# A change to a kernel

A Trainium2 kernel in Tile. Each change is traced through the code before it is run; then its result is given, and at the end why.

## The inputs

From the reference program:

~~~python
kernel_name = 'mk_conv_attn_hybrid_d2_conv_nchw128_f0ea8f'
~~~

The reference program's inputs, by name, type and shape:

~~~text
x: float32 [4, 128, 64, 64]
L0_conv_w_off: float32 [18, 128, 3, 3]
L0_conv_b_off: float32 [18]
L0_conv_w_mask: float32 [9, 128, 3, 3]
L0_conv_b_mask: float32 [9]
L0_conv_weight: float32 [128, 128, 3, 3]
L0_conv_bias: float32 [128]
L1_attn_rx_theta: float32 [8]
L1_attn_ry_theta: float32 [8]
L1_attn_w_comb: float32 [128, 128]
L1_attn_b_comb: float32 [128]
L1_attn_w1: float32 [512, 8]
L1_attn_b1: float32 [512]
L1_attn_w2: float32 [128, 512]
L1_attn_b2: float32 [128]
L1_attn_g1: float32 [128]
L1_attn_beta1: float32 [128]
L1_attn_g2: float32 [128]
L1_attn_beta2: float32 [128]
L1_ffn_router_w: float32 [128, 8]
L1_ffn_router_b: float32 [8]
L1_ffn_expert_w: float32 [8, 128, 128]
L1_ffn_expert_b: float32 [8, 128]
~~~

## The kernel

This version passes the check below. Parts that the changes do not touch are left out, as marked.

~~~python
import math
from contextlib import ExitStack
import concourse.bass as bass
import concourse.tile as tile
from concourse import mybir
from concourse.masks import make_identity
from concourse._compat import with_exitstack
F32 = mybir.dt.float32
I32 = mybir.dt.int32
F32R = mybir.dt.float32r
AF = mybir.ActivationFunctionType
ALU = mybir.AluOpType
# ... lines 13 to 18 stand in the diff
C = 128
HH = 64
WW = 64
NPOS = HH * WW
NBLK = NPOS // P
CH = 512
NCH = NPOS // CH
KK = 9
HEADS = 16
HD = 8
NGRP = 4
FFN = 512
NE = 8
TW = WW + 3
LO = -2.0
HI = HH + 0.5
ROUND = 12582912.0
LAG = 2
# ... lines 37 to 43 stand in the diff
QR = HEADS * QW + 24
PI2_A = 6.28125
PI2_B = 2.0 * math.pi - PI2_A
SIN = (-0.1666666596354223, 0.00833324210801853, -0.00019822735835019672, 2.6347445557912756e-06)
class Beside:
    STEP = 1.82
    RATE = 0.44
    LATE = 0.50
    def __init__(self):
        self.now = self.credit = self.dve = self.pool = self.bank = 0.0
# ... lines 54 to 59 stand in the diff
            self.queue.append(job)
            self._sort()
    def _sort(self):
        self.queue.sort(key=lambda j: (j["rank"], j["late"]))
    def _next(self, job):
        job["need"] = next(job["gen"], None)
        return job["need"] is not None
    def _run(self, job):
        pe, dve, lat, hold, _ = job["need"]
        end = self.now
        if pe:
            end = self.now + 0.45 + pe
# ... lines 72 to 75 left out
        if pe and hold is not None:
            self.bank = end
            self.lock = job if hold else None
        job["ready"] = end + lat if lat >= 0.0 and (pe or lat) else self.now
        self.floor = 0.0
        if not self._next(job):
            self.queue.remove(job)
        job["ready"] = max(job["ready"], self.floor)
    def _fits(self, job, backlog):
        pe, dve, lat, hold, after = job["need"]
        if max(job["ready"], after) > self.now + 0.3:
            return False
        if (dve or not pe) and self.dve - self.now > backlog:
            return False
        return not pe or hold is None or not (
            self.lock not in (None, job) or (self.lock is None and self.bank > self.now + 0.4)
# ... lines 92 to 97 stand in the diff
                job = next(
                    (j for j in self.queue
                     if (j["need"][0] > 0) == fills and self._fits(j, limit)), None
                )
                if job is None or (fills and self.credit - job["need"][0] < -self.LATE):
                    break
                self._run(job)
    def rank(self, name, rank):
        for j in self.queue:
            if j["name"] == name:
                j["rank"] = rank
        self._sort()
# ... lines 110 to 121 stand in the diff
        return self.pool + 6.0
    def powered(self):
        self.pool = max(self.pool, self.dve + 0.2) + 1.1
# ... lines 125 to 130 stand in the diff
            job = left[0] if left[0]["need"][3] is None else self.lock or left[0]
            self._run(job)
FREE = -1.0
def need(pe=0.0, dve=0.0, lat=0.0, hold=False, after=0.0):
    return pe, dve, lat, hold, after
def ve(n, ops=1):
    return ops * (0.17 + n / 960.0)
MM256 = 0.44
MM128 = 0.23
def tr(n):
    return 0.13 + 0.115 * n
# ... lines 142 to 164 left out
):
    nc = tc.nc
    NB = x.shape[0]
    xf = x.rearrange("b c h w -> b c (h w)")
    of = out.rearrange("b c h w -> b c (h w)")
    cpool = ctx.enter_context(tc.tile_pool(name="const", bufs=1))
    big = ctx.enter_context(tc.tile_pool(name="big", bufs=1))
    work = ctx.enter_context(tc.tile_pool(name="work", bufs=2))
    dram = ctx.enter_context(tc.tile_pool(name="table", bufs=1, space=DRAM))
# ... lines 174 to 176 left out
    beside = Beside()
    prepared = {}
    progress = {}
    featuring = []
    alone = []
    def misc(name):
        if alone:
            return ps_s.tile([P, 2, 512], F32, tag="sc", name=name)[:, 0, :]
        return ps_m.tile([P, 512], F32, tag="misc", name=name)
    def by_columns(dst, lhsT, rhs, start, stop):
        for c in range(0, P, 32):
            nc.tensor.matmul(
                dst[c : c + 32], lhsT=lhsT[:, c : c + 32], rhs=rhs, start=start, stop=stop
            )
    ident = cpool.tile([P, P], F32, name="ident")
    make_identity(nc, ident)
    expo = cpool.tile([P, 4], F32, name="expo")
# ... lines 194 to 210 left out
    grid_sb = load(grid, [P, NBLK, 18], "grid_sb")
    wconv_sb = load(wconv, [P, KK, C], "wconv_sb")
    bconv_sb = load(bconv.rearrange("o c -> c o"), [P, 1], "bconv_sb")
    rx_sb = load_bc(rx, HD, "rx_sb")
    ry_sb = load_bc(ry, HD, "ry_sb")
    wcomb_sb = load(wcomb, [P, C], "wcomb_sb")
    b1_sb = load(b1, [P, FFN // P], "b1_sb")
    w2_sb = load(w2, [P, FFN // P, C], "w2_sb")
    vec_sb = cpool.tile([P, 6, C], F32, name="vec_sb")
    for i in range(6):
        nc.scalar.dma_start(out=vec_sb[:, i, :], in_=vecs[i : i + 1, :].to_broadcast([P, C]))
# ... lines 222 to 225 left out
    rb_sb = load_bc(rb, NE, "rb_sb")
    ew_sb = load(ew, [P, NE, C], "ew_sb")
    eb_sb = load(eb, [NE, C], "eb_sb")
    w1_4 = work.tile([32, FFN], F32, tag="f2", name="w1_4", bufs=NF2)
    for i in range(4):
        nc.scalar.dma_start(out=w1_4[HD * i : HD * (i + 1), :], in_=w1)
# ... lines 232 to 245 stand in the diff
    def cosine(dst, a, n, r, cost):
        nc.vector.tensor_scalar(n, a, 1.0 / (2.0 * math.pi), ROUND, ALU.mult, ALU.add)
        nc.vector.tensor_scalar(n, n, ROUND, None, ALU.subtract)
        yield need(dve=2 * cost)
        for part in (PI2_A, PI2_B):
            nc.vector.scalar_tensor_tensor(a, n, -part, a, ALU.mult, ALU.add)
        yield need(dve=3 * cost)
        nc.vector.tensor_scalar(n, a, -1.0, -math.pi / 2.0, ALU.mult, ALU.add)
        nc.vector.scalar_tensor_tensor(a, a, -math.pi / 2.0, n, ALU.add, ALU.max)
        yield need(dve=2 * cost)
        nc.vector.tensor_tensor(n, a, a, ALU.mult)
        nc.vector.tensor_scalar(r, n, -SIN[-1], None, ALU.mult)
        yield need(dve=(len(SIN) - 1) * cost)
        for c in SIN[-2::-1]:
            nc.vector.scalar_tensor_tensor(r, r, -c, n, ALU.add, ALU.mult)
        yield need(dve=cost)
        nc.vector.scalar_tensor_tensor(dst, r, -1.0, a, ALU.add, ALU.mult)
# ... lines 263 to 275 stand in the diff
        t = big.tile([P, 4, QR], F32, name=f"fx{i}")
        nc.gpsimd.memset(t, 0.0)
        h = t[:, :, : HEADS * QW].rearrange("p j (h d) -> p j h d", d=QW)
# ... lines 279 to 294 stand in the diff
        ]
    x2d = parked([P, 4, C], "x2d", NB)
    fqd = parked([NGRP, P, 4, QG + 24], "fqd")
    kTd = parked([P * NGRP, CH], "kTd")
    qTd = parked([P * NGRP, CH], "qTd")
# ... lines 300 to 305 stand in the diff
    ]
    def group_norm(b, xc, got):
        st = work.tile([P, 8, 6], F32, tag="gn_st", name=f"gn_st{b}")
        for i in range(8):
            yield need(dve=ve(512))
            nc.vector.bn_stats(st[:, i, :], xc[:, 512 * i : 512 * (i + 1)])
        yield need(dve=0.3, lat=0.3)
        mv = work.tile([P, 2], F32, tag="gn_mv", name=f"gn_mv{b}")
        nc.vector.bn_aggr(mv, st)
        yield need(pe=0.31, dve=0.4, lat=0.3)
        pm = misc(f"gn_pm{b}")
# ... lines 317 to 320 left out
        nc.vector.tensor_tensor(d, mv[:, 0:1], mg, ALU.subtract)
        nc.vector.scalar_tensor_tensor(d, d, d, mv[:, 1:2], ALU.mult, ALU.add)
        yield need(pe=0.31, dve=0.2, lat=0.2)
        pv = misc(f"gn_pv{b}")
# ... lines 325 to 327 left out
        got.extend((mg, rs))
    def corner_table(b, xc, mg, rs, tab):
        tv = tab.rearrange("(y x) (k c) -> y x k c", x=TW, c=C)
        for ch in range(NBLK // 8):
            yield need(dve=ve(1024), lat=0.3)
            part = xc[:, 1024 * ch : 1024 * (ch + 1)]
            nc.vector.tensor_scalar(part, part, mg, rs, ALU.subtract, ALU.mult)
            tok = work.tile([P, 3, 4 * C], F32, tag="v", name=f"tok{b}_{ch}", bufs=NV)
            tok = tok.rearrange("p k (q c) -> p (k q) c", c=C)[:, :8]
            for i in range(0, 8, 4):
                yield need(pe=tr(4), dve=ve(512), lat=FREE)
                pt = misc(f"tok_ps{b}_{ch}_{i}")
                for n in range(4):
                    j = 8 * ch + i + n
                    nc.tensor.transpose(
                        pt[:, C * n : C * (n + 1)], xc[:, P * j : P * (j + 1)], ident
                    )
# ... lines 345 to 358 stand in the diff
        for half in range(2):
            blk = slice(HB * half, HB * (half + 1))
            def temp(name, n):
                return work.tile([P, HB, n], F32, tag="p2", name=f"{name}{b}_{half}", bufs=NP2)
            for n, k in enumerate((4, 0, 1, 2, 3, 5, 6, 7, 8)):
                for top in range(0, 8, 4):
                    last = n == KK - 1 and top == 4
                    yield need(pe=MM256, dve=ve(512) if last else 0.0, lat=0.2 if last else FREE, hold=not last)
                    if n == 0 and top == 0:
                        po = misc(f"om_ps{b}_{half}")
                        p3 = po.rearrange("p (h w) -> p h w", w=WW)
                    dy, dx = k // 3 - 1, k % 3 - 1
                    for c in range(4):
                        r0 = 32 * half + 8 * c
                        ra, rb_ = max(r0 + top, -dy), min(r0 + top + 4, HH - dy)
                        ca, cb = max(0, -dx), min(WW, WW - dx)
                        nc.tensor.matmul(
# ... lines 376 to 378 left out
                            start=(n == 0 and top == 0), stop=last,
                        )
            oc = work.tile([P, 512], F32, tag="p2", name=f"oc{b}_{half}", bufs=NP2)
# ... lines 382 to 384 left out
            pt = misc(f"oc_ps{b}_{half}")
# ... lines 386 to 402 left out
            nc.vector.tensor_scalar(fl, fl, ROUND, None, ALU.subtract)
            nc.vector.tensor_tensor(up, fl, p, ALU.is_gt)
            yield need(dve=ve(288, 2))
            nc.vector.tensor_tensor(fl, fl, up, ALU.subtract)
            nc.vector.tensor_tensor(p, p, fl, ALU.subtract)
# ... lines 408 to 412 left out
            nc.vector.tensor_scalar(
                ix, of_axis(fl, 0), float(TW), 2.0 * TW + 2.0, ALU.mult, ALU.add
# ... lines 415 to 417 left out
            nc.vector.tensor_scalar(up, p, -1.0, 1.0, ALU.mult, ALU.add)
            for dy in range(2):
                yield need(dve=ve(144, 3), lat=0.2)
                nc.vector.tensor_tensor(ix, of_axis(p if dy else up, 0), mk, ALU.mult)
                for dx in range(2):
                    nc.vector.tensor_tensor(
                        wt[:, blk, :, 2 * dy + dx], ix, of_axis(p if dx else up, 1), ALU.mult
# ... lines 425 to 432 stand in the diff
                nc.gpsimd.indirect_dma_start(
                    out=v[:, k, :], out_offset=None, in_=tab,
# ... lines 435 to 441 stand in the diff
            nc.vector.tensor_tensor(v4, v4, w12[:, :, None].to_broadcast([P, 12, C]), ALU.mult)
# ... lines 443 to 499 stand in the diff
            if i % 2 == 0:
                yield need(dve=2 * (ve(128) + 0.15))
            st = work.tile([P, 6], F32, tag=f"{tag}_st", name=f"{tag}_st", bufs=4)
            nc.vector.bn_stats(st, src[:, i, :])
            nc.vector.bn_aggr(mv[:, i, :], st)
        yield need(dve=0.2, lat=0.2)
        nc.vector.tensor_copy(mean, mv[:, :, 0])
        rsqrt(rstd, mv[:, :, 1], 1e-5, 4, f"{tag}_t")
    def normalized(dst, src, mean, rstd):
        for i in range(4):
            nc.vector.tensor_scalar(
                dst[:, i, :], src[:, i, :], mean[:, i : i + 1], rstd[:, i : i + 1],
                ALU.subtract, ALU.mult,
            )
    def features(b, ch, x2, mean, rstd):
        yield from layer_norm_stats(x2, mean, rstd, "lt")
        def temp(name, shape=(P, 4 * C), dt=F32):
            return work.tile(list(shape), dt, tag="p2", name=f"{name}{b}_{ch}", bufs=NP2)
        fx, f4 = fxs[ch % NFX]
# ... lines 519 to 525 stand in the diff
        nc.vector.tensor_tensor(a8, x8, rx_sb[:, None, :].to_broadcast([P, 64, HD]), ALU.add)
        yield from cosine(a, a, n, r, ve(512))
        c8 = a.rearrange("p (j h d) -> p j h d", j=4, d=HD)
        q8 = n.rearrange("p (j h d) -> p j h d", j=4, d=HD)
        yield need(dve=ve(64, 7))
        nc.vector.tensor_tensor(q8[:, :, :, 0], c8[:, :, :, 1], c8[:, :, :, 2], ALU.mult)
        for d in range(3, HD):
            nc.vector.tensor_tensor(q8[:, :, :, 0], q8[:, :, :, 0], c8[:, :, :, d], ALU.mult)
        yield need(dve=ve(64, 7), lat=0.2)
# ... lines 535 to 543 stand in the diff
            nc.tensor.transpose(pt[:, P * i : P * (i + 1)], n[:, P * i : P * (i + 1)], ident)
# ... lines 545 to 556 stand in the diff
        xs = big.tile([P, KK, CH], F32, tag="xs", name=f"xc{b}")
        xc = xs.rearrange("p k n -> p (k n)")[:, :NPOS]
        for i in range(4):
            nc.sync.dma_start(
# ... lines 561 to 566 stand in the diff
        yield from corner_table(b, xc, *got, tab)
# ... lines 568 to 573 stand in the diff
    def temp2(name, shape=(P, 4, C)):
        return work.tile(list(shape), F32, tag="f2", name=name, bufs=NF2)
    def transposed(src, tag, got):
        yield need(pe=tr(4), dve=ve(512), lat=0.2)
        pt = misc(f"{tag}_ps")
        for i in range(4):
            nc.tensor.transpose(pt[:, P * i : P * (i + 1)], src[:, i, :], ident)
        t = temp2(f"{tag}T", (P, 512))
        nc.vector.tensor_copy(t, pt)
        got.append(t)
    def attention_out(b, ch, r, aT, a4):
        yield need(dve=ve(512))
        nc.vector.tensor_tensor(r, r, bc4(b_comb), ALU.add)
        yield need(dve=ve(512), lat=0.2)
        nc.vector.tensor_tensor(aT, aT, a4.rearrange("p i c -> p (i c)"), ALU.mult)
        for i in range(4):
            if i % 2 == 0:
                yield need(pe=2 * MM128, dve=ve(512) if i else 0.0, lat=0.0 if i else FREE, hold=not i)
            if i == 0:
                po = misc(f"ao_ps{b}_{ch}")
            by_columns(
# ... lines 595 to 600 left out
        yield need(dve=ve(128, 4))
        normalized(a4, r, m, rs)
        yield need(dve=ve(512, 2), lat=0.2)
        nc.vector.tensor_tensor(a4, a4, bc4(g1), ALU.mult)
        nc.vector.tensor_tensor(a4, a4, bc4(beta1), ALU.add)
    def feed_forward(b, ch, x4, a4):
# ... lines 607 to 610 left out
        yield need(dve=3 * ve(32))
# ... lines 612 to 614 left out
        yield need(dve=ve(32, 4), lat=0.2)
# ... lines 616 to 619 left out
        yield need(pe=tr(4), dve=ve(512), lat=0.2)
# ... lines 621 to 635 left out
        yield need(dve=ve(512))
        nc.vector.tensor_tensor(a4, a4, bc4(b2), ALU.add)
        for i in range(4):
            for f in range(FFN // P):
                if f % 2 == 0:
                    last = i == 3 and f == 2
# ... lines 642 to 652 left out
        yield need(dve=ve(128, 4))
        normalized(a4, a4, m, rs)
        yield need(dve=ve(512, 2))
        nc.vector.tensor_tensor(a4, a4, bc4(g2), ALU.mult)
        nc.vector.tensor_tensor(a4, a4, bc4(beta2), ALU.add)
        yield need(dve=ve(512))
        nc.vector.tensor_tensor(x4, x4, a4, ALU.add)
    def experts(b, ch, x4):
# ... lines 661 to 663 left out
        yield need(dve=ve(128, 4), lat=0.2)
        u = temp2(f"u{b}_{ch}")
        normalized(u, x4, m, rs)
        got = []
# ... lines 668 to 676 left out
        yield need(pe=MM128, dve=ve(128), lat=0.2)
# ... lines 678 to 685 left out
        yield need(pe=tr(1), dve=ve(32, 3), lat=2.0)
        pt = misc(f"lt_ps{b}_{ch}")
# ... lines 688 to 708 left out
        yield need(dve=ve(32, 3), lat=0.2)
# ... lines 710 to 712 left out
        yield need(pe=tr(4), dve=ve(512), lat=0.2)
# ... lines 714 to 728 left out
        for i in range(4):
            ws = [temp2(f"eo{b}_{ch}_{i}_{hf}") for hf in range(2)]
            for hf in range(2):
                for part in range(2):
                    yield need(pe=MM256, dve=ve(512) if part else 0.0, lat=FREE, hold=not part)
                    if part == 0:
                        pe = misc(f"e_ps{b}_{ch}_{i}_{hf}")
                    e0 = 4 * hf + 2 * part
                    by_columns(
                        pe[:, 256 * part : 256 * (part + 1)], uT[:, P * i : P * (i + 1)],
                        ew_sb[:, e0 : e0 + 2, :].rearrange("p e c -> p (e c)"), True, True,
                    )
                nc.vector.tensor_tensor(
                    ws[hf], pe.rearrange("p (e c) -> p e c", c=C),
                    gt[:, i, 4 * hf : 4 * (hf + 1), None].to_broadcast([P, 4, C]), ALU.mult,
                )
            yield need(dve=ve(512))
            w = ws[0]
            nc.vector.tensor_tensor(w, w, ws[1], ALU.add)
            yield need(dve=ve(256) + ve(128, 2), lat=0.2)
            nc.vector.tensor_tensor(w[:, :2, :], w[:, :2, :], w[:, 2:4, :], ALU.add)
            nc.vector.tensor_tensor(w[:, 0, :], w[:, 0, :], w[:, 1, :], ALU.add)
# ... lines 751 to 757 stand in the diff
        rows = atd[b][ch].rearrange("g (h d) n -> (g h) d n", d=32)
        aT = temp2(f"aT{b}_{ch}", (P, CH))
        nc.sync.dma_start(out=aT, in_=rows[:, :HD])
        rd = work.tile([P, CH // HD], F32, tag="rd", name=f"rd{b}_{ch}")
        nc.sync.dma_start(out=rd, in_=rows[:, HD].rearrange("h (q n) -> h q n", q=HD))
# ... lines 763 to 787 stand in the diff
        st = work.tile([P, 4, 4, P], F32, tag="st", name=f"st{run}_{t}", bufs=1)
        beside.dve = max(beside.dve, beside.now + 0.9)
        for pr in range(2):
            nc.vector.transpose(
                out=st[:, :, 2 * pr : 2 * pr + 2, :].rearrange("p o h (q j) -> p o (h q) j", j=32),
                in_=es[pr].rearrange("p h (q o i) -> p o (h q) i", o=4, i=32),
# ... lines 794 to 810 stand in the diff
        for kt in range(4):
            e, landed = fetched.pop((run, kt))
            for half in range(2):
                yield need(pe=MM256, hold=None, after=landed)
                for t in (2 * half, 2 * half + 1):
                    for h in range(4):
                        nc.tensor.matmul(
                            acc[32 * h : 32 * (h + 1), P * kt : P * (kt + 1)],
                            lhsT=qf[:, t, QW * h : QW * h + 32],
                            rhs=e[:, :, h, 32 * t : 32 * (t + 1)],
                            start=False, stop=False,
                        )
# ... lines 823 to 828 stand in the diff
        active.append(True)
        while done:
            yield from finish(*done.pop(0))
        active.pop()
    def load_keys(b, g, c):
        k = work.tile([P, CH], F32R, tag="kT", name=f"kT{b}_{g}_{c}", bufs=NKT)
        nc.sync.dma_start(out=k.bitcast(F32), in_=kTd[b % 2][c][P * g : P * (g + 1)])
        q = work.tile([P, 4, QG + 24], F32, tag="qf", name=f"qf{b}_{g}_{c}", bufs=NKT)
        nc.sync.dma_start(out=q, in_=fqd[b % 2][c][g])
        keys[b, g, c] = (k, q)
    def load_queries(run):
        b, g, sc = runs[run][:3]
        if run not in queries and (b, sc) in prepared:
            q = work.tile([P, CH], F32R, tag="qT", name=f"qT{run}", bufs=3)
            nc.sync.dma_start(out=q.bitcast(F32), in_=qTd[b % 2][sc][P * g : P * (g + 1)])
            queries[run] = q
    def scores(run, t):
        b, g = runs[run][:2]
        ps = [
            ps_s.tile([P, 2, 512], F32, tag="sc", name=f"sc{run}_{t}_{pr}") for pr in range(2)
# ... lines 849 to 865 left out
        b, g, _, ts, _ = runs[run]
# ... lines 867 to 876 left out
    runs = []
    gives, takes = set(), {}
    for c in range(NCH):
        last = c == NCH - 1
        for sc in range(c):
            runs.append((0, 0, sc, range(4 * c, 4 * c + 4), LAST if last else MORE))
        runs.append((0, 0, c, range(4 * c + 4), WHOLE if last else FIRST))
    for b in range(NB):
        if b < NB - 1:
            order = [
                (g, sc) for i in range(0, NCH, 2) for g in range(NGRP) for sc in (i, i + 1)
            ]
        else:
            order = [(g, sc) for sc in range(NCH) for g in range(NGRP)]
        for g, sc in order:
            if (b, g) == (0, 0):
                continue
            taken = every[4 * sc - 4 : 4 * sc] if sc - 1 in SHARE[b] else ()
            shared = every[4 * sc + 4 : 4 * sc + 8] if sc in SHARE[b] else ()
            ts = [t for t in every if t not in taken and t not in shared]
            for i, t in enumerate(shared):
                ts.insert(3 + 7 * i, t)
                gives.add((len(runs), t))
            if taken:
                takes[len(runs)] = sc - 1
            runs.append((b, g, sc, ts, WHOLE))
    steps = [(run, t) for run, r in enumerate(runs) for t in r[3]]
    ends = [0]
    for r in runs:
# ... lines 906 to 916 stand in the diff
        if (b, g) == (0, 0):
            for c in (sc, t // 4):
                if prepared.get((b, c), beside.now + 1.0) > beside.now:
                    return False
                if (b, g, c) not in keys:
                    load_keys(b, g, c)
        load_queries(run)
        return True
    def left(run, c):
        ts = runs[run][3]
        used = [i for i, t in enumerate(ts) if t // 4 == c]
        return used[-1] if used else len(ts) - 6
    es = []
# ... lines 930 to 936 stand in the diff
                issued += 1
            elif issued <= n:
                if beside.has("prepare"):
# ... lines 940 to 945 stand in the diff
            following = runs[run + 1] if run + 1 < len(runs) else None
            at = n - ends[run]
            streaming = (b, g) == (0, 0)
            for m in (n, n + 1):
                if m < issued and steps[m] in gives:
                    gives.remove(steps[m])
# ... lines 952 to 956 left out
            if b + 1 < NB:
                share = (n - begun) / (of_batch[b] - 80 - begun)
                beside.rank("prepare", 2 if progress.get(b + 1, 0.0) > share else 0.5)
            beside.step(backlog)
            if issued <= n + LAG and issued < len(steps) and at_hand(issued):
                continue
            if t == ts[0]:
                acc = ps_a.tile([P, 512], F32, tag="acc", name=f"acc{run}")
                if not beside.has("prepare") and b + 1 < NB and (b + 1, 0) not in prepared:
                    beside.rate = beside.RATE
                    begun = n
                    beside.add("prepare", prepare(b + 1), 2)
            if following:
                if following[0] != b and at == 0:
                    beside.drain("prepare")
# ... lines 972 to 978 stand in the diff
                    fetch(run + 1, 1)
            if at == len(ts) - 1:
                beside.drain("turned")
            context(acc, run, t, es.pop(0))
            n += 1
            if at == 0 and run in takes:
                beside.add("turned", from_turned(run, acc), -1)
            if at < len(ts) - 1:
                continue
            beside.dve = max(beside.dve, beside.now + 1.9) + ve(512)
            if kind == FIRST:
                parts[sc] = temp2(f"part{sc}", (P, 512))
                nc.vector.tensor_copy(parts[sc], acc)
            elif kind == MORE:
                nc.vector.tensor_tensor(parts[sc], parts[sc], acc, ALU.add)
            else:
                cu = work.tile([P, 512], F32, tag="cu", name=f"cu{run}")
                if kind == LAST:
                    nc.vector.tensor_tensor(cu, parts.pop(sc), acc, ALU.add)
# ... lines 998 to 1005 stand in the diff
        return np.asarray(i[name])
    def taps(w):
        return w.transpose(1, 2, 3, 0).reshape(C, KK, -1)
    def row(name):
        return a(name).reshape(1, -1)
    pos = np.arange(NPOS)
    tap = np.arange(KK)
    gy = (pos // WW - 1)[:, None] + (tap // 3)[None, :]
    gx = (pos % WW - 1)[:, None] + (tap % 3)[None, :]
    grid = np.stack([gy, gx], -1).reshape(NBLK, P, 18).transpose(1, 0, 2).astype(np.float32)
    ch = np.arange(C)
# ... lines 1017 to 1044 left out
def kernel(**inputs):
# ... lines 1046 to 1051 left out
    for name, t in host_layout(inputs).items():
        arrays[f"in_{name}_dram"] = t
        args.append(
            nc.dram_tensor(
# ... lines 1056 to 1059 left out
    args.append(nc.dram_tensor("out_0_dram", shape, F32, kind="ExternalOutput").ap())
# ... lines 1061 to 1064 left out
~~~

## The check

Each version is built for the chip and then run in the instruction-level simulator with its race detector on. The run must end, and the outputs must be finite and agree with the reference within bounds. A version can fail by a data race, a semaphore race, a deadlock, NaN or inf, wrong values, a read of memory that it has not written, or a refusal by the build. The simulator fills memory that was never written with NaN and refuses most reads of bytes that still belong to an earlier tile. Tile gives a tile its slot at its first write; tiles of one tag take their slots in the order in which the code first writes them, while other ready work may be reordered; a deadlock over slots is found when the kernel is built.

## Change 1, to the kernel above

~~~diff
--- before.py
+++ after.py
@@ -13,6 +13,8 @@
 AX = mybir.AxisListType
 PE = mybir.EngineType.PE
 DVE = mybir.EngineType.DVE
+SP = mybir.EngineType.SP
+POOL = mybir.EngineType.Pool
 PSUM = bass.MemoryType.PSUM
 DRAM = bass.MemoryType.DRAM
 P = 128
@@ -37,7 +39,7 @@
 SHARE = ((0, 2, 4, 6), (0, 1, 2, 3, 4, 5, 6)) * 2
 NKT = 8
 NP2 = 8
-NV = 4
+NV = 3
 NF2 = 13
 QW = 12
 QG = 4 * QW
@@ -54,6 +56,16 @@
         self.lock = None
         self.rate = self.RATE
         self.queue = []
+        self.deferred = []
+    def later(self, when, emit):
+        self.deferred.append((when, emit))
+    def flush(self, until=None):
+        while self.deferred:
+            due = min(self.deferred, key=lambda d: d[0])
+            if until is not None and due[0] > until:
+                return
+            self.deferred.remove(due)
+            due[1]()
     def add(self, name, gen, rank, first=False):
         job = dict(name=name, gen=gen, rank=rank, late=not first, ready=self.now, need=None)
         if self._next(job):
@@ -92,6 +104,7 @@
         )
     def step(self, backlog):
         self.now += self.STEP
+        self.flush(self.now)
         self.credit = min(self.credit + self.rate, self.RATE)
         for fills, limit in ((False, min(0.8, backlog)), (True, backlog), (False, backlog)):
             for _ in range(1 if fills else 8):
@@ -110,12 +123,18 @@
     def has(self, name):
         return any(j["name"] == name for j in self.queue)
     def force(self, name):
-        job = next(j for j in self.queue if j["name"] == name)
-        if self.lock not in (None, job):
-            job = self.lock
-        pe, dve, lat, hold, after = job["need"]
-        self.now = max(self.now, job["ready"], after, self.dve - 2.0, self.bank if pe else 0.0)
+        def begin(job):
+            pe, dve, lat, hold, after = job["need"]
+            return max(self.now, job["ready"], after, self.dve - 2.0, self.bank if pe else 0.0)
+        jobs = [j for j in self.queue if j["name"] == name]
+        if self.lock in jobs:
+            jobs = [j for j in jobs if j is self.lock or not j["need"][0]]
+        elif self.lock is not None:
+            jobs = [self.lock]
+        job = min(jobs, key=begin)
+        self.now = begin(job)
         self.credit = 0.0
+        self.flush(self.now)
         self._run(job)
     def gathered(self):
         self.pool = max(self.pool, self.now + 1.0) + 5.2
@@ -125,6 +144,7 @@
         self.floor = self.pool + 0.3
     def drain(self, name=None):
         while True:
+            self.flush()
             left = [j for j in self.queue if name is None or j["name"] == name]
             if not left:
                 return
@@ -232,14 +252,8 @@
     is_lo = cpool.tile([32, 1], F32, name="is_lo")
     is_hi = cpool.tile([32, 1], F32, name="is_hi")
     pick = ident[:32, :32].rearrange("p (r l d) -> p l r d", l=2, d=HD)
-    nc.vector.tensor_reduce(is_hi, pick[:, 0], AX.XY, ALU.add)
-    nc.vector.tensor_reduce(is_lo, pick[:, 1], AX.XY, ALU.add)
     w1_h = work.tile([32, FFN], F32R, tag="f2", name="w1_h", bufs=NF2)
     w1_x = cpool.tile([32, FFN], F32R, name="w1_x")
-    nc.vector.tensor_copy(w1_h, w1_4)
-    nc.vector.tensor_tensor(w1_4, w1_4, w1_h.bitcast(F32), ALU.subtract)
-    nc.vector.tensor_scalar(w1_h, w1_h.bitcast(F32), is_hi, None, ALU.mult)
-    nc.vector.scalar_tensor_tensor(w1_x, w1_4, is_lo, w1_h.bitcast(F32), ALU.mult, ALU.add)
     down = cpool.tile([P, NE], F32, name="down")
     for e in range(NE):
         nc.vector.memset(down[:, e : e + 1], float(NE - e))
@@ -263,13 +277,22 @@
     def rsqrt(dst, var, eps, n, tag):
         t = work.tile([P, n], F32, tag=tag, name=tag)
         nc.vector.tensor_scalar(t, var, eps, None, ALU.add)
-        nc.gpsimd.tensor_tensor(dst, t, expo[:, :n], ALU.pow)
+        beside.later(
+            beside.dve, lambda: nc.gpsimd.tensor_tensor(dst, t, expo[:, :n], ALU.pow)
+        )
         beside.powered()
     cry = cpool.tile([P, HD], F32, name="cry")
     cry_n = cpool.tile([P, HD], F32, name="cry_n")
     cry_r = cpool.tile([P, HD], F32, name="cry_r")
-    for _ in cosine(cry, ry_sb, cry_n, cry_r, 0.0):
-        pass
+    def settle():
+        nc.vector.tensor_reduce(is_hi, pick[:, 0], AX.XY, ALU.add)
+        nc.vector.tensor_reduce(is_lo, pick[:, 1], AX.XY, ALU.add)
+        nc.vector.tensor_copy(w1_h, w1_4)
+        nc.vector.tensor_tensor(w1_4, w1_4, w1_h.bitcast(F32), ALU.subtract)
+        nc.vector.tensor_scalar(w1_h, w1_h.bitcast(F32), is_hi, None, ALU.mult)
+        nc.vector.scalar_tensor_tensor(w1_x, w1_4, is_lo, w1_h.bitcast(F32), ALU.mult, ALU.add)
+        for _ in cosine(cry, ry_sb, cry_n, cry_r, 0.0):
+            pass
     NFX = 2
     fxs = []
     for i in range(NFX):
@@ -279,16 +302,14 @@
         nc.gpsimd.memset(h[:, :, :, HD : HD + 1], 1.0)
         fxs.append((t, h))
     NTAB = 2
-    tabs = []
+    tabs = [dram.tile([TW * TW, 4 * C], F32, name=f"tab{i}") for i in range(NTAB)]
     zero = work.tile([P, 3, 4 * C], F32, tag="v", name="zero", bufs=NV)[:TW, :2]
-    nc.vector.memset(zero, 0.0)
-    for i in range(NTAB):
-        t = dram.tile([TW * TW, 4 * C], F32, name=f"tab{i}")
-        tv = t.rearrange("(y x) c -> y x c", x=TW)
+    nc.gpsimd.memset(zero, 0.0)
+    def borders(tab):
+        tv = tab.rearrange("(y x) c -> y x c", x=TW)
         for s in (0, TW - 2):
             nc.sync.dma_start(out=tv[s : s + 2].rearrange("y x c -> x y c"), in_=zero)
             nc.sync.dma_start(out=tv[2 : TW - 2, s : s + 2, :], in_=zero[: TW - 4])
-        tabs.append(t)
     def parked(shape, name, n=2):
         return [
             [dram.tile(shape, F32, name=f"{name}{i}_{c}") for c in range(NCH)] for i in range(n)
@@ -300,6 +321,7 @@
     xtd = parked([P, 4, C], "xtd", NB)
     rdd = parked([HEADS, HD, CH // HD], "rdd", NB)
     atd = parked([NGRP, P, CH], "atd", NB)
+    smd = [dram.tile([32, KK, 4, 4, P], F32, name=f"smd{i}") for i in range(2)]
     etd = [
         [[dram.tile([P, 4, 4 * P], F32, name=f"etd{g}_{i}_{kt}") for kt in range(4)] for i in range(2)]
         for g in range(NGRP)
@@ -345,14 +367,17 @@
                 nc.vector.tensor_copy(
                     tok[:, i : i + 4, :], pt.rearrange("p (i c) -> p i c", c=C)
                 )
-            for par in range(2):
-                for k in range(4):
-                    y0 = 16 * ch + par + 2 - k // 2
-                    x0 = 2 - k % 2
-                    nc.sync.dma_start(
-                        out=tv[y0 : y0 + 15 : 2, x0 : x0 + WW, k, :].rearrange("y x c -> x y c"),
-                        in_=tok[WW * par : WW * (par + 1)],
-                    )
+            def put(ch=ch, tok=tok):
+                for par in range(2):
+                    for k in range(4):
+                        y0 = 16 * ch + par + 2 - k // 2
+                        x0 = 2 - k % 2
+                        queue = nc.scalar if b == 0 and k % 2 else nc.sync
+                        queue.dma_start(
+                            out=tv[y0 : y0 + 15 : 2, x0 : x0 + WW, k].rearrange("y x c -> x y c"),
+                            in_=tok[WW * par : WW * (par + 1)],
+                        )
+            beside.later(beside.dve, put)
     def offsets(b, xn, idx, wt):
         xn3 = xn.rearrange("p (h w) -> p h w", w=WW)
         HB = NBLK // 2
@@ -425,8 +450,10 @@
                     )
     def deform(b, tab, idx, wt):
         AHEAD = NV - 1
-        units = [(j, kg) for j in range(NBLK) for kg in range(3)]
-        def gather(j, kg):
+        units = [
+            (ch, kg, j) for ch in range(NCH) for kg in range(3) for j in range(4 * ch, 4 * ch + 4)
+        ]
+        def gather(_, kg, j):
             v = work.tile([P, 3, 4 * C], F32, tag="v", name=f"v{b}_{j}_{kg}", bufs=NV)
             for k in range(3):
                 kk = 3 * kg + k
@@ -435,7 +462,10 @@
                     in_offset=bass.IndirectOffsetOnAxis(ap=idx[:, j, kk : kk + 1], axis=0),
                 )
             return v, beside.gathered()
-        def weigh(v, landed, j, kg):
+        ahead = [gather(*units[n]) for n in range(AHEAD)]
+        for n, (ch, kg, j) in enumerate(units):
+            progress[b] = 0.1 + 0.9 * n / len(units)
+            v, landed = ahead.pop(0)
             v4 = v.rearrange("p k (q c) -> p (k q) c", c=C)
             w12 = wt[:, j, 3 * kg : 3 * kg + 3, :].rearrange("p k q -> p (k q)")
             yield need(dve=ve(1536), after=landed)
@@ -443,57 +473,74 @@
             yield need(dve=ve(768) + ve(384))
             nc.vector.tensor_tensor(v[:, :, : 2 * C], v[:, :, : 2 * C], v[:, :, 2 * C :], ALU.add)
             nc.vector.tensor_tensor(v[:, :, :C], v[:, :, :C], v[:, :, C : 2 * C], ALU.add)
-        ahead = [gather(*units[n]) for n in range(AHEAD)]
-        yield from weigh(*ahead[0], *units[0])
-        for n, (j, kg) in enumerate(units):
-            progress[b] = 0.1 + 0.9 * n / len(units)
+            if j % 4 == 0:
+                tr9 = work.tile([P, 3, 4, 4, 32], F32, tag="tr", name=f"tr{b}_{ch}_{kg}", bufs=1)
+            yield need(dve=ve(384))
+            for k in range(3):
+                nc.vector.transpose(
+                    out=tr9[:, k, :, j % 4, :],
+                    in_=v[:, k, :C].rearrange("p (c i) -> p c i", i=32),
+                )
             if n + AHEAD < len(units):
-                ahead.append(gather(*units[n + AHEAD]))
-            if n + 1 < len(units):
-                yield from weigh(*ahead[1], *units[n + 1])
-            v, _ = ahead.pop(0)
-            ch, i = divmod(j, 4)
-            if i == 0 and kg == 0:
-                sT = big.tile([P, KK, CH], F32, tag="xs", name=f"sT{b}_{ch}")
-                xr = work.tile([P, CH], F32, tag="p2", name=f"xr{b}_{ch}", bufs=NP2)
-                nc.sync.dma_start(out=xr, in_=xf[b, :, CH * ch : CH * (ch + 1)])
-            yield need(pe=tr(3), dve=ve(384), lat=FREE)
-            pt = misc(f"sT_ps{b}_{j}_{kg}")
-            for k in range(3):
-                nc.tensor.transpose(pt[:, P * k : P * (k + 1)], v[:, k, :C], ident)
-            nc.vector.tensor_copy(
-                sT[:, 3 * kg : 3 * kg + 3, P * i : P * (i + 1)],
-                pt[:, : 3 * P].rearrange("p (k c) -> p k c", c=P),
-            )
-            if i < 3 or kg < 2:
+                beside.later(beside.dve, lambda u=units[n + AHEAD]: ahead.append(gather(*u)))
+            if j % 4 < 3:
                 continue
-            for k in range(KK):
-                for hf in range(2):
-                    last = k == KK - 1 and hf == 1
-                    yield need(pe=MM256, dve=ve(512) if last else 0.0, lat=0.2 if last else FREE, hold=not last)
-                    if k == 0 and hf == 0:
-                        po = misc(f"conv_ps{b}_{ch}")
-                    by_columns(
-                        po[:, 256 * hf : 256 * (hf + 1)], wconv_sb[:, k, :],
-                        sT[:, k, 256 * hf : 256 * (hf + 1)], k == 0 and hf == 0, last,
+            while kg == 0 and len(featuring) > 1:
+                yield need(lat=1.0)
+            def put(ch=ch, kg=kg, tr9=tr9):
+                for o in range(4):
+                    nc.sync.dma_start(
+                        out=smd[ch % 2][:, 3 * kg : 3 * kg + 3, :, o].rearrange(
+                            "i k c n -> i (k c) n"
+                        ),
+                        in_=tr9[32 * o : 32 * (o + 1)].rearrange("p k c j t -> p (k c) (j t)"),
                     )
-            nc.vector.scalar_tensor_tensor(xr, po, bconv_sb, xr, ALU.add, ALU.add)
-            while featuring:
-                yield need(lat=1.0)
-            yield need(pe=tr(4), dve=ve(512))
-            pt = misc(f"x2_ps{b}_{ch}")
-            for k in range(4):
-                nc.tensor.transpose(pt[:, P * k : P * (k + 1)], xr[:, P * k : P * (k + 1)], ident)
-            x2 = work.tile([P, 4, C], F32, tag="p2", name=f"x2_{b}_{ch}", bufs=NP2)
-            nc.vector.tensor_copy(x2, pt.rearrange("p (i c) -> p i c", c=C))
-            nc.sync.dma_start(out=x2d[b][ch], in_=x2)
-            mean = work.tile([P, 4], F32, tag="lt_m", name=f"mean{b}_{ch}")
-            rstd = work.tile([P, 4], F32, tag="lt_r", name=f"rstd{b}_{ch}")
-            if b == 0:
-                yield from features(b, ch, x2, mean, rstd)
-            else:
+            beside.later(beside.dve, put)
+            if kg == 2:
+                while featuring:
+                    yield need(lat=1.0)
                 featuring.append(True)
-                beside.add("prepare", features(b, ch, x2, mean, rstd), 0.5, True)
+                beside.later(
+                    beside.dve + 0.1,
+                    lambda ch=ch: beside.add("prepare", convolved(b, ch), 0.5, True),
+                )
+    def convolved(b, ch):
+        xr = work.tile([P, CH], F32, tag="p2", name=f"xr{b}_{ch}", bufs=NP2)
+        nc.sync.dma_start(out=xr, in_=xf[b, :, CH * ch : CH * (ch + 1)])
+        yield need(lat=2.5)
+        sT = big.tile([P, KK, CH], F32, tag="xs", name=f"sT{b}_{ch}")
+        for c in range(4):
+            nc.sync.dma_start(
+                out=sT[32 * c : 32 * (c + 1)],
+                in_=smd[ch % 2][:, :, c].rearrange("i k o n -> i k (o n)"),
+            )
+        yield need(lat=6.0)
+        for k in range(KK):
+            for hf in range(2):
+                last = k == KK - 1 and hf == 1
+                yield need(pe=MM256, dve=ve(128, 4) if last else 0.0, lat=0.2 if last else FREE, hold=not last)
+                if k == 0 and hf == 0:
+                    po = misc(f"conv_ps{b}_{ch}")
+                by_columns(
+                    po[:, 256 * hf : 256 * (hf + 1)], wconv_sb[:, k, :],
+                    sT[:, k, 256 * hf : 256 * (hf + 1)], k == 0 and hf == 0, last,
+                )
+        for o in range(4):
+            of_block = xr.rearrange("p (j o t) -> p j o t", o=4, t=32)[:, :, o]
+            nc.vector.scalar_tensor_tensor(
+                of_block, po[:, P * o : P * (o + 1)].rearrange("p (j t) -> p j t", t=32), bconv_sb,
+                of_block, ALU.add, ALU.add,
+            )
+        yield need(pe=tr(4), dve=ve(512))
+        pt = misc(f"x2_ps{b}_{ch}")
+        for k in range(4):
+            nc.tensor.transpose(pt[:, P * k : P * (k + 1)], xr[:, P * k : P * (k + 1)], ident)
+        x2 = work.tile([P, 4, C], F32, tag="p2", name=f"x2_{b}_{ch}", bufs=NP2)
+        nc.vector.tensor_copy(x2, pt.rearrange("p (i c) -> p i c", c=C))
+        beside.later(beside.dve, lambda: nc.sync.dma_start(out=x2d[b][ch], in_=x2))
+        mean = work.tile([P, 4], F32, tag="lt_m", name=f"mean{b}_{ch}")
+        rstd = work.tile([P, 4], F32, tag="lt_r", name=f"rstd{b}_{ch}")
+        yield from features(b, ch, x2, mean, rstd)
     def layer_norm_stats(src, mean, rstd, tag):
         mv = work.tile([P, 4, 2], F32, tag=f"{tag}_mv", name=f"{tag}_mv")
         for i in range(4):
@@ -519,7 +566,10 @@
         xt, a, n, r = temp("xt"), temp("ra"), temp("rn"), temp("rr")
         yield need(dve=ve(128, 4))
         normalized(xt.rearrange("p (i c) -> p i c", c=C), x2, mean, rstd)
-        nc.sync.dma_start(out=xtd[b][ch].rearrange("p i c -> p (i c)"), in_=xt)
+        beside.later(
+            beside.dve,
+            lambda: nc.sync.dma_start(out=xtd[b][ch].rearrange("p i c -> p (i c)"), in_=xt),
+        )
         yield need(dve=ve(512, 2))
         a8 = a.rearrange("p (h d) -> p h d", d=HD)
         x8 = xt.rearrange("p (h d) -> p h d", d=HD)
@@ -535,9 +585,11 @@
         nc.vector.tensor_tensor(q8[:, :, :, 1], c8[:, :, :, 0], c8[:, :, :, 1], ALU.mult)
         for d in range(2, HD):
             nc.vector.tensor_tensor(q8[:, :, :, d], q8[:, :, :, d - 1], c8[:, :, :, d], ALU.mult)
-        nc.gpsimd.tensor_copy(f4[:, :, :, :HD], q8)
-        for g in range(NGRP):
-            nc.sync.dma_start(out=fqd[b % 2][ch][g], in_=fx[:, :, QG * g : QG * (g + 1) + 24])
+        beside.later(beside.dve, lambda: nc.gpsimd.tensor_copy(f4[:, :, :, :HD], q8))
+        def put_values():
+            for g in range(NGRP):
+                nc.sync.dma_start(out=fqd[b % 2][ch][g], in_=fx[:, :, QG * g : QG * (g + 1) + 24])
+        beside.later(beside.dve + 2.0, put_values)
         yield need(pe=tr(4), dve=ve(512, 2))
         pt = misc(f"fT_ps{b}_{ch}")
         for i in range(4):
@@ -545,12 +597,14 @@
         hi, lo = temp("hiT"), temp("loT")
         nc.vector.tensor_copy(hi.bitcast(F32R), pt)
         nc.vector.tensor_tensor(lo.bitcast(F32R), pt, hi, ALU.subtract)
-        for part, fT in enumerate((hi, lo)):
+        def put(part, fT):
             kd = kTd[b % 2][ch].rearrange("(h l r d) n -> l r h d n", l=2, r=2, d=HD)
             qd = qTd[b % 2][ch].rearrange("(h r l d) n -> l r h d n", l=2, r=2, d=HD)
             for rep in range(2):
                 nc.sync.dma_start(out=kd[part, rep], in_=fT)
                 nc.sync.dma_start(out=qd[part, rep], in_=fT)
+        beside.later(beside.dve - ve(512), lambda: put(0, hi))
+        beside.later(beside.dve, lambda: put(1, lo))
         prepared[b, ch] = beside.dve + 7.0
         featuring.clear()
     def prepare(b):
@@ -561,6 +615,9 @@
                 out=xc[:, 1024 * i : 1024 * (i + 1)], in_=xf[b, :, 1024 * i : 1024 * (i + 1)]
             )
         tab = tabs[b % NTAB]
+        if b == 0:
+            for t in tabs:
+                borders(t)
         yield need(lat=8.0)
         got = []
         yield from group_norm(b, xc, got)
@@ -568,6 +625,8 @@
         idx = work.tile([P, NBLK, KK], I32, tag="idx", name=f"idx{b}", bufs=1)
         wt = work.tile([P, NBLK, KK, 4], F32, tag="wt", name=f"wt{b}", bufs=1)
         yield from offsets(b, xc, idx, wt)
+        if b == 0:
+            settle()
         yield from deform(b, tab, idx, wt)
     def bc4(v):
         return v[:, None, :].to_broadcast([P, 4, C])
@@ -751,7 +810,11 @@
             nc.vector.tensor_tensor(x4[:, i, :], x4[:, i, :], w[:, 0, :], ALU.add)
         got = []
         yield from transposed(x4, f"y{b}_{ch}", got)
-        nc.sync.dma_start(out=of[b, :, CH * ch : CH * (ch + 1)], in_=got.pop())
+        y = got.pop()
+        beside.later(
+            beside.dve,
+            lambda: nc.sync.dma_start(out=of[b, :, CH * ch : CH * (ch + 1)], in_=y),
+        )
     def finish(b, ch):
         x4 = temp2(f"x4_{b}_{ch}")
         nc.sync.dma_start(out=x4, in_=x2d[b][ch])
@@ -763,25 +826,28 @@
         r = temp2(f"r{b}_{ch}")
         nc.sync.dma_start(out=r, in_=xtd[b][ch])
         yield need(lat=4.0)
-        yield need(dve=0.6)
+        yield need(dve=0.6, lat=0.1)
         nc.vector.reciprocal(rd, rd)
+        yield need(lat=3.5)
         nc.sync.dma_start(out=rdd[b][ch].rearrange("h q n -> (h q) n"), in_=rd)
+        yield need(lat=6.0)
         a4 = temp2(f"a4_{b}_{ch}")
         nc.sync.dma_start(
             out=a4.rearrange("p i c -> p (i c)"),
             in_=rdd[b][ch].rearrange("h q n -> h (q n)")[:, None, :].to_broadcast([HEADS, HD, CH]),
         )
-        yield need(lat=6.0)
         yield from attention_out(b, ch, r, aT, a4)
         yield from feed_forward(b, ch, x4, a4)
         yield from experts(b, ch, x4)
     def park_context(b, g, sc, cu):
-        nc.sync.dma_start(out=atd[b][sc][g], in_=cu)
-        groups[b, sc] = groups.get((b, sc), 0) + 1
-        if groups[b, sc] == NGRP:
-            done.append((b, sc))
-            if len(active) < 2:
-                beside.add("finish", finishing(), 1 + len(active))
+        def put():
+            nc.sync.dma_start(out=atd[b][sc][g], in_=cu)
+            groups[b, sc] = groups.get((b, sc), 0) + 1
+            if groups[b, sc] == NGRP:
+                done.append((b, sc))
+                if len(active) < 2:
+                    beside.add("finish", finishing(), 1 + len(active))
+        beside.later(beside.dve, put)
     def turn(es, run, t):
         b, g, sc = runs[run][:3]
         c, kt = divmod(t, 4)
@@ -794,17 +860,23 @@
             )
             beside.dve += ve(1024)
         turned = etd[g][sc % 2][kt].rearrange("(o i) r x -> r i o x", i=32)
-        for r in range(4):
-            nc.sync.dma_start(
-                out=turned[r], in_=st[32 * r : 32 * (r + 1)].rearrange("p o h x -> p o (h x)")
-            )
+        def put():
+            for r in range(4):
+                nc.sync.dma_start(
+                    out=turned[r], in_=st[32 * r : 32 * (r + 1)].rearrange("p o h x -> p o (h x)")
+                )
+            turning.discard((g, sc % 2, kt))
+        turning.add((g, sc % 2, kt))
+        beside.later(beside.dve, put)
     def fetch(run, kt):
+        if (runs[run][1], takes[run] % 2, kt) in turning:
+            beside.flush()
         e = work.tile([P, 4, 4, P], F32, tag="et", name=f"et{run}_{kt}", bufs=2)
         nc.sync.dma_start(
             out=e.rearrange("p r h x -> p (r h x)"),
             in_=etd[runs[run][1]][takes[run] % 2][kt].rearrange("p r x -> p (r x)"),
         )
-        fetched[run, kt] = e, beside.now + 9.0
+        fetched[run, kt] = e, beside.now + 12.0
     def from_turned(run, acc):
         b, g, sc = runs[run][:3]
         qf = keys[b, g, takes[run]][1]
@@ -823,6 +895,7 @@
             if kt + 2 < 4:
                 fetch(run, kt + 2)
     keys, queries = {}, {}
+    turning = set()
     fetched = {}
     groups, done, active = {}, [], []
     def finishing():
@@ -906,11 +979,6 @@
         ends.append(ends[-1] + len(r[3]))
     of_batch = {runs[i][0]: ends[i + 1] for i in range(len(runs))}
     parts = {}
-    alone.append(True)
-    beside.add("prepare", prepare(0), 2)
-    while (0, 0) not in prepared:
-        beside.force("prepare")
-    alone.clear()
     def at_hand(step):
         run, t = steps[step]
         b, g, sc = runs[run][:3]
@@ -930,7 +998,13 @@
     moved = [0] * len(runs)
     n = issued = begun = 0
     beside.rate = 1.0
-    with tc.manual_schedule(engines={PE, DVE}):
+    with tc.manual_schedule(engines={PE, DVE, SP, POOL}):
+        alone.append(True)
+        beside.add("prepare", prepare(0), 2)
+        while (0, 0) not in prepared:
+            beside.force("prepare")
+        beside.flush()
+        alone.clear()
         while n < len(steps):
             if issued < len(steps) and issued <= n + LAG and at_hand(issued):
                 es.append(scores(*steps[issued]))
@@ -940,6 +1014,7 @@
                     beside.force("prepare")
                 else:
                     beside.now += beside.STEP
+                    beside.flush(beside.now)
                 continue
             run, t = steps[n]
             b, g, sc, ts, kind = runs[run]
@@ -972,7 +1047,10 @@
                 if at == min(4, len(ts) - 1):
                     load_queries(run + 1)
                 while following[:2] != (b, g) and moved[run] < NCH and left(run, moved[run]) <= at:
-                    load_keys(*following[:2], moved[run])
+                    beside.later(
+                        beside.now + 1.2 * beside.STEP,
+                        lambda k=(*following[:2], moved[run]): load_keys(*k),
+                    )
                     moved[run] += 1
                 if run + 1 in takes and at == len(ts) - 5:
                     fetch(run + 1, 0)
@@ -998,8 +1076,8 @@
                 else:
                     nc.vector.tensor_copy(cu, acc)
                 park_context(b, g, sc, cu)
-    alone.append(True)
-    beside.drain()
+        alone.append(True)
+        beside.drain()
 def host_layout(i):
     import numpy as np
     def a(name):
~~~

### Trace

1. Hunks in order.
- `SP`, `POOL` constants are added; they feed `manual_schedule`. `NV` goes 4→3 (tag `v`).
- `Beside` gains `later`/`flush`; `step`, `force` and `drain` flush; `force` picks the earliest startable job.
- The `w1_h`/`w1_x`/`is_lo`/`cry` setup moves into `settle()`. `rsqrt` defers its Pool `pow`.
- `zero` is set by Pool; the table borders move into `prepare(0)`. DRAM `smd` is added. `corner_table` stores are deferred, some on the scalar queue.
- `deform`: units reordered, PE transposes replaced by 32×32 DVE transposes into `tr9` (tag `tr`, bufs=1), stored to `smd`. A separate job `convolved` loads `sT` (tag `xs`, bufs=1).
- Stores in `features`, `experts`, `park_context` and `turn` are deferred. `fetch` flushes when `turning` holds its key. `load_keys` is deferred by 1.2 steps.
- The first `prepare(0)` and the last `drain` move inside the manual schedule.

2. Space. Tag `v` loses one slot of 3·512·4 = 6144 bytes. `tr9` is 3·4·4·32·4 = 6144 bytes. The net is 0.

3. Layout. The DVE transpose works on 32×32 blocks: `tr9[32o+i,k,c,j,t] = v[32o+t,k,32c+i]`. The store puts this at `smd[i,k,c,o,(j t)]`. The merge `(k c)` has strides 2048 and 512 with c of size 4, so it is regular. The load gives `sT[32c+i,k,(o j t)]`, channel on partitions as the conv needs. The token is 128j+32o+t. The add reads `po[:, P*o : P*(o+1)]` as `(j t)` and `xr` as `(j o t)` at `o`, the same token. Every DMA has its partition in dim 0 on the SBUF side. The one PSUM input of `scalar_tensor_tensor` is legal, and `bconv_sb` is a [P,1] scalar. Values agree.

4. Does `ahead.pop(0)` ever meet an empty list? AHEAD=2. n=0 pops unit 0 and defers gather 2 at D0=`beside.dve`. n=1 pops unit 1. n=2 pops gather 2, after the three yields of n=1. In `force` those carry dve costs of about 1.77 and 1.54, so by the third `now >= D0+3.3-2.0`, and `self.flush(self.now)` precedes `_run`. In `step` the third part needs `dve-now <= backlog` with dve about D0+3.3, while D0 exceeds `now` if it was set in that step; that needs a backlog above 3.3. The lines that set `backlog` are left out. For the last units `n + AHEAD < len(units)` stops new gathers at 96. `drain` flushes before every run. It closes for `force` and `drain`.

5. `tr9` with one slot: is its `put` emitted before the next `tr9` is first written? It is deferred to the same D and the next first write comes after three more yields, so step 4 applies. `v` with 3 slots: two ahead plus one in use; gather n+2 takes the slot of unit n-1, whose DVE transposes were emitted earlier. Pool in program order waits only on earlier work.

6. Deferred `pow`: could `normalized` be emitted before it, reading an unwritten `rstd`? `powered` sets pool to at least dve+1.3 and floor to pool+0.3; `job["ready"]` takes the floor. `_fits` admits it only at `now >= ready-0.3`, past the deferred time, and `step` flushes at its start. `features` and `corner_table` yield before their reads. Closed.

7. `smd[ch % 2]`: the `put` of kg 2 is due at dve, the job `convolved` at dve+0.1, and its load comes after that. `flush` takes the smallest time first, so write precedes read. Chunk ch+2 rewrites the half only after `featuring` was emptied by ch. DRAM dependencies are then tracked in that order.

8. `features`: copy into `f4` at dve, `put_values` at dve+2.0, in order. The key and query stores are due by dve and `prepared` is dve+7.0. `at_hand` compares with `now`, which moves only together with a flush. `load_queries` tests only membership. For batch 0, `sc=c` comes after runs whose keys already passed the time test; for later batches `drain("prepare")` flushes at `at == 0`, ahead of the load at 4. Closed. Tag `p2`: xr, x2, xt, a, n, r, hi, lo are 8 of NP2=8, one `convolved` at a time.

9. `load_keys` late by 1.2 steps: with a taken chunk, `left` gives len-6, emission falls by len-3, and the next run's scores are issued at len-2. In time. Except for the chunk that the run's last step reads, its SP load waits for PE reads already emitted. The `fetch` guard flushes the store of `turn`. `st` has one slot, but shared tiles lie 7 steps apart, about 12.7 of model time.

10. `settle()` writes `w1_x`, `is_lo` and `cry` before the first `features`; `experts` comes later still. `zero` is read by `borders` before any `tok` takes its slot. The corner stores come out before the first gather because `offsets` has many yields between.

11. Does `force` run out of jobs? While `(0,0)` is not prepared, `deform` is queued, and its yields move `now` until `convolved` is added. In the main loop, with no job, `now += STEP` and a flush follow. A `hold` lock keeps other PE jobs off the bank in `force`.

12. One gap: after the last unit of batch 0, `deform` has ended and `convolved(0,7)` is still deferred, so `has("prepare")` is false. If that iteration has `t == ts[0]`, `prepare(1)` would be added and would write `xc` (tag `xs`, one slot) before `sT0_7`, and SP in program order would wait on `xc` readers emitted behind it: a deadlock. It needs coincidence. Gathers cost 5.2 each, 12 per chunk, so the last unit falls near model time 437, inside the c=6 runs (about 394 to 489). These have 7 starts in 52 steps, and the window is one or two steps. The chance is perhaps one in six, decided by constants not all printed.

13. Final `drain`: each pass flushes, so `park_context` can add `finish` before `left` is taken, and the last `y` store is emitted before return.

14. Weighing: no fault is certain. The riskiest new access is `sT` through `smd`, closed by the due times dve and dve+0.1 and the layout match. The remaining doubt is the coincidence of step 12, a deadlock, and behind it the unseen backlog of step 4. The forecast is a pass.

Verdict before the run: it passes the check (chance of passing: 70 in 100).

### Result

The version deadlocked.

~~~text
DeadlockException: Deadlock detected!
Tile sT0_7_5983 (needed by I-5984, InstDMACopy from kernel.py::513) is waiting for a slot of tag 'xs' of pool 'big' (bufs=1); all of that tag's slots are held by xc1_5958.
If the tiles on a line above must be live at the same time, raise bufs= for their tag or give some of them another tag.
  line 1139, in kernel: with _tile.TileContext(nc) as tc:
~~~

## Trying a fix

Step 12 found this fault: `has("prepare")` is false while `convolved(0,7)` is only deferred. `xc1_5958` then holds the one slot of tag `xs`, and `sT0_7_5983` waits for it. A repair must hold back `prepare(b + 1)` until the last chunk is prepared.

~~~diff
--- before.py
+++ after.py
@@ -1038,5 +1038,8 @@
             if t == ts[0]:
                 acc = ps_a.tile([P, 512], F32, tag="acc", name=f"acc{run}")
-                if not beside.has("prepare") and b + 1 < NB and (b + 1, 0) not in prepared:
+                if (
+                    not beside.has("prepare") and b + 1 < NB
+                    and (b, NCH - 1) in prepared and (b + 1, 0) not in prepared
+                ):
                     beside.rate = beside.RATE
                     begun = n
~~~

`prepared[b, NCH - 1]` is set only after `convolved(b, 7)` has emitted its load and all reads of `sT`, so `xc` takes the `xs` slot behind them. For batch 0 a later run start adds the job; later batches begin fully drained. The patch adds no space. Batch 1 starts a run later, which moves the modelled times, and the unseen `backlog` of step 4 could still hide a second fault. A pass is the likelier outcome. Chance of passing: 77 in 100.

The patched version passed the check.

The run confirms the ordering cause; the patched version was not run on a chip. The patch cures the fault. Outside the gap `has("prepare")` is false only once `prepared[b, NCH - 1]` is set, so the added test holds nothing else back. "A repair must hold back `prepare(b + 1)`" is too strong: for the slot of `xs` it is enough that `prepare(b + 1)` comes after the last reads of `sT` have been emitted, before `features` has ended. "Batch 1 starts a run later" is inexact: `prepare(1)` waits for the first run start at which the test holds, perhaps several runs on.

## Why change 1 failed

Tag `xs` has one slot for `xc{b}` and `sT{b}_{ch}`, and slots go in the order of first writes. Before the change `deform` wrote and read `sT` itself, so `has("prepare")` stayed true until the last `sT` had been read. The deferred `beside.add` removed that protection for the last chunk.

On a chip. The build stops while the instructions are being ordered, so no program exists and nothing reaches a chip.

The trace in hindsight. Step 12 found the exact cause, but discounted it: "It needs coincidence", "perhaps one in six". The estimate rested on "Gathers cost 5.2 each". `gathered` also returns `self.pool + 6.0`, and gather n+2 is deferred only while unit n is handled. A gather requested at T thus lands at T + 12.2 or later, so two units take about 12 and one about 6 or more. 96 units at 5.2 is about 499, at 6 about 576, so the figure of 437, which is 84 units at 5.2, had no sound basis, and neither had the one in six. That does not show where the last unit falls. The unguarded gap was plain in the print and called for a failing verdict or a much lower chance.

Step 5 also closes `tr9` with "step 4 applies", though step 4 closes only for `force` and `drain`, not for `step`. The patched version passed with those lines unchanged, so that gap did not fail in the check.

To carry over. When a job is added through a deferred callback and another job takes slots of the same tag, check that the test which holds the other job back, such as `has("prepare")`, still does so until the callback runs. An unguarded gap of emission order should not be priced by a rough timing estimate.
